# A change to a kernel

A Trainium2 kernel in raw Bass. Each change is traced through the code before it is run; then its result is given, and at the end why.

## The inputs

From the reference program:

~~~python
kernel_name = 'mk_xattn_ffn_d1_seqx_r8_8a40aa'
~~~

The reference program's inputs, by name, type and shape:

~~~text
x: float32 [4, 256, 128]
ctx_768: float32 [4, 256, 96]
L0_xattn_q_w: float32 [128, 128]
L0_xattn_q_b: float32 [128]
L0_xattn_kv_w: float32 [96, 256]
L0_xattn_kv_b: float32 [256]
L0_xattn_proj_w: float32 [128, 128]
L0_xattn_proj_b: float32 [128]
L0_ffn_ln1_w: float32 [128]
L0_ffn_ln2_w: float32 [128]
L0_ffn_Wq: float32 [128, 128]
L0_ffn_bq: float32 [128]
L0_ffn_Wk: float32 [128, 32]
L0_ffn_bk: float32 [32]
L0_ffn_Wv: float32 [128, 32]
L0_ffn_bv: float32 [32]
L0_ffn_qn_w: float32 [8]
L0_ffn_kn_w: float32 [8]
L0_ffn_Wg: float32 [8, 8]
L0_ffn_bg: float32 [8]
L0_ffn_Wo: float32 [128, 128]
L0_ffn_bo: float32 [128]
L0_ffn_Wr: float32 [128, 8]
L0_ffn_br: float32 [8]
L0_ffn_W1: float32 [8, 128, 512]
L0_ffn_b1: float32 [8, 512]
L0_ffn_W2: float32 [8, 256, 128]
L0_ffn_b2: float32 [8, 128]
~~~

## The kernel

This version passes the check below. Parts that the changes do not touch are left out, as marked.

~~~python
import numpy as np
import concourse.bass as bass
from concourse import mybir
from contextlib import ExitStack
B, T, C = 4, 256, 128
CD = 96
H, HD = 16, 8
G = 4
E, HID = 8, 256
P = 128
TT = T // P
NT = B * TT
QKV = C + 2 * G * HD
NPART = 3
ROWS = NPART * NPART * HD
KROWS = 96
RING = 3
PRING = 4
# ... lines 19 to 30 stand in the diff
    ctx = ExitStack()
    with ctx:
        def sb(name, shape, dt=fp32):
            return ctx.enter_context(nc.sbuf_tensor(name, shape, dt))
        def ps(name, cols):
            return ctx.enter_context(nc.psum_tensor(name, [P, cols], fp32))
        def sem(name):
            return ctx.enter_context(nc.semaphore(name))
        X = sb("X", [P, NT, C])
        CT = sb("CT", [CD, B * T])
        COL = sb("COL", [P, NCOL])
        ROW = sb("ROW", [P, NROW])
        WQ, WK, WV = sb("WQ", [C, C]), sb("WK", [CD, C]), sb("WV", [CD, C])
        WP, WQKV = sb("WP", [C, C]), sb("WQKV", [C, QKV])
# ... lines 45 to 51 stand in the diff
        TRIB = sb("TRIB", [P, 4, P], bf16)
        ROPE = sb("ROPE", [P, TT, 2, HD])
        REV = sb("REV", [P, E])
        NEGHALF = sb("NEGHALF", [P, 64])
# ... lines 56 to 66 stand in the diff
        XN = sb("XN", [P, TT, C])
# ... lines 68 to 78 left out
        EX = [sb(f"EX{i}", [P, 4 * T]) for i in range(PRING)]
# ... lines 80 to 96 left out
        QN = sb("QN", [P, TT, NH2 * HD])
# ... lines 98 to 127 stand in the diff
        pool_step = sem("pool_step")
        act_step = sem("act_step")
        scores = sem("scores")
        probs = sem("probs")
        masked = sem("masked")
        pv = sem("pv")
        mx_scores = sem("mx_scores")
        mx_taken = sem("mx_taken")
# ... lines 136 to 153 left out
        o_sb = sem("o_sb")
# ... lines 155 to 175 left out
        xp = sem("xp")
        ss3 = sem("ss3")
        rstd3 = sem("rstd3")
        h2 = sem("h2")
        h2_t = sem("h2_t")
        h2t = sem("h2t")
        lg_ps = sem("lg_ps")
# ... lines 183 to 191 stand in the diff
        def has(i, n=NE):
# ... lines 193 to 195 left out
        BOTH = {"o_sb": 1, "o_t": 2, "on_t": 3}
        def at(step, k, i):
            for table, first, n in ((AT1, 0, B), (AT2, B, B), (BOTH, 0, NE)):
# ... lines 199 to 204 stand in the diff
            if e < B:
                u, q, half = k // 4, k // 2 % 2, k % 2
                return range(4 * u + 2 * half, 4 * u + 2 * half + 2), q, T
# ... lines 208 to 211 left out
        def banks_before(e):
            return sum(nbanks(i) for i in range(e))
# ... lines 214 to 216 left out
        def _(sp):
# ... lines 218 to 228 left out
            def stack(e):
# ... lines 230 to 239 left out
                sp.dma_start(QA[e % RING][0:ROWS, :, :].rearrange("p h t -> p (h t)"),
                             q_rows[e].rearrange("i j (d h) t -> (i j d) (h t)", h=H)).then_inc(stacked[e % RING], 16)
                sp.wait_ge(k_out, 16 * NPART * (e + 1))
                sp.dma_start(KA[e % RING][0:ROWS, 0:nk, :].rearrange("p h t -> p (h t)"),
                             k_e.rearrange("i j (d h) t -> (i j d) (h t)", h=nk)).then_inc(stacked[e % RING], 16)
            for k in range(SLOTS):
                if has(k, B):
# ... lines 247 to 258 stand in the diff
            def link(ins):
                n[0] += 1
                ins.then_inc(pool_step, 1)
                pool.wait_ge(pool_step, n[0])
# ... lines 263 to 293 left out
            pool.wait_ge(ld["tri"], 16)
            for j in range(4):
                pool.tensor_copy(TRIB[:, j, :], TRI[:, :]).then_inc(cst, 1)
            pool.wait_ge(ld["x0"], 16)
            pool.wait_ge(ld["x1"], 16)
# ... lines 299 to 306 stand in the diff
                    pool.wait_ge(hz, b)
# ... lines 308 to 317 stand in the diff
                pool.wait_ge(qkvs, b + 1)
# ... lines 319 to 322 left out
                if b >= RING:
                    pool.wait_ge(pv, BEATS * (B + b - RING + 1))
# ... lines 325 to 329 left out
            def rms3(b):
# ... lines 331 to 333 left out
                rsqrt(SS3[:, 1, :], SS3[:, 0, :], TT, 1.0 / C, 1e-6).then_inc(rstd3, 1)
            def causal(e, i):
                u, kt = i // 2, i % 2
                w = T if kt == 0 else P
                g = BEATS * e + i
                pool.wait_ge(probs, g + 1)
# ... lines 340 to 345 stand in the diff
                        ln1_rstd(k)
                    if B <= k - 2 < NE:
# ... lines 348 to 357 left out
                    if b is not None:
                        ln2_rstd(b)
# ... lines 360 to 368 stand in the diff
            def link(ins):
                n[0] += 1
                ins.then_inc(act_step, 1)
                act.wait_ge(act_step, n[0])
            act.dma_start(ID[:, :], ident).then_inc(ld["id"], 16)
            act.dma_start(WQ[:, :], wq).then_inc(ld["wqk"], 16)
            act.dma_start(ROW[:, :], rows.broadcast_to([P, NROW])).then_inc(ld["rows"], 16)
            act.dma_start(TRI[:, :], tri).then_inc(ld["tri"], 16)
            act.dma_start(WP[:, :], wp).then_inc(ld["wp"], 16)
            act.dma_start(WQKV[:, :], wqkv).then_inc(ld["wqkv"], 16)
            act.dma_start(ROPE[:, :, :, :], rope).then_inc(ld["rope"], 16)
            act.dma_start(WG[:, :], wg).then_inc(ld["wg"], 16)
# ... lines 381 to 387 stand in the diff
                if e:
                    act.wait_ge(q_out, 16 * NPART * e)
                    act.wait_ge(k_out, 16 * NPART * e)
                act.wait_ge(qkf, e + 1)
# ... lines 392 to 397 stand in the diff
                    act.wait_ge(part1, e)
            for k in range(SLOTS):
                for i in range(BEATS):
# ... lines 401 to 413 left out
                    if i == 1 and has(k, B):
# ... lines 415 to 419 left out
                        act.activation(QKF[:, 1, :], MS[:, T:2 * T], ACT.Identity,
                                       bias=COL[:, C_KB:C_KB + 1]).then_inc(qkf, 1)
# ... lines 422 to 429 left out
                    if b is not None:
# ... lines 431 to 433 left out
                        act.activation(QKF[0:G * HD, 1, :], MS[0:G * HD, T:2 * T], ACT.Copy,
                                       scale=COL[0:G * HD, C_KN:C_KN + 1]).then_inc(qkf, 1)
                        split(b + 4)
                    b = at("wo", k, i)
                    if b is not None:
                        act.wait_ge(xp, b + 1)
# ... lines 440 to 452 stand in the diff
                        act.wait_ge(pv, BEATS * (b + 1))
                        if b:
                            act.wait_ge(o_t, b)
                        act.activation(OS[:, :], O[:, :], ACT.Copy).then_inc(o_sb, 1)
                    b = at("on_t", k, i)
                    if b is not None:
# ... lines 459 to 464 left out
                        act.activation(ONT[:, :], MS[:, 0:T], ACT.Copy).then_inc(ont, 1)
                    b = at("gate", k, i)
                    if b is not None:
# ... lines 468 to 473 stand in the diff
                        if k > 1:
                            act.wait_ge(m_rows[(k - 2) % RING], 32 * ring_uses(k - 2))
                        act.activation(MTS[:, :], MSB[0:2 * TT * H, 0:P], ACT.Copy).then_inc(mts, 1)
                        act.wait_ge(mts, k)
                        for part in range(2):
# ... lines 479 to 495 stand in the diff
            def link(ins):
                n[0] += 1
                ins.then_inc(dve_step, 1)
                dve.wait_ge(dve_step, n[0])
# ... lines 500 to 506 left out
            def maxima(e, k):
# ... lines 508 to 512 left out
                dve.tensor_reduce(out=NEGM[:, q, heads[0]:heads[-1] + 1],
                                  in_=MX[g % 2][:, 0:len(heads) * w].rearrange("p (h t) -> p h t", t=w),
                                  axis=AX.X, op=ALU.max, negate=True).then_inc(mx_taken, 1)
            def values(b):
# ... lines 517 to 521 left out
                for s in range(2):
                    for t in range(TT):
                        last = dve.tensor_tensor(
                            VA[b % RING][:, t, :, 8 * s:8 * s + 8]
                            .rearrange("p (r s j) c -> p r s j c", s=2, j=4)[:, :, s, :, :],
                            MS[:, C * t:C * t + C].rearrange("p (r s j c) -> p r s j c", s=2, j=4, c=HD)[:, :, s, :, :],
# ... lines 528 to 533 stand in the diff
                        b = k
# ... lines 535 to 537 left out
                        statistics(X[:, TT * b:TT * b + TT, :], ST, MV1).then_inc(mv1, 1)
# ... lines 539 to 553 left out
                    if b is not None:
# ... lines 555 to 572 left out
                        dve.tensor_reduce(out=SSQ[:, :], in_=SQ[:, :, :].rearrange("p t (c h) -> p t h c", c=HD),
                                          axis=AX.X, op=ALU.add).then_inc(ssq, 1)
# ... lines 575 to 589 left out
                        dve.tensor_tensor(QN[:, :, C:C + G * HD].rearrange("p t (c h) -> p t c h", c=HD),
                                          ROT[:, :, :, H:NH2],
                                          rq_[:, :, None, H:NH2].broadcast_to([P, TT, HD, G]), ALU.mult).then_inc(qn, 1)
                    b = at("wo", k, i)
                    if b is not None:
                        dve.wait_ge(wo_ps, b + 1)
                        dve.wait_ge(z_ready, b + 1)
                        if b:
# ... lines 598 to 612 stand in the diff
                        dve.wait_ge(lg_ps, b + 1)
                        link(dve.tensor_tensor(LG[:, :, :], MS[:, 0:TT * E].rearrange("p (t e) -> p t e", t=TT),
                                               ROW[:, None, R_BR:R_BR + E].broadcast_to([P, TT, E]), ALU.add))
# ... lines 616 to 657 left out
                    if b is not None:
# ... lines 659 to 661 left out
                        dve.scalar_tensor_tensor(GT[:, :], TH[:, :], 1.0, ONT[:, :], ALU.add, ALU.mult)                            .then_inc(gated, 1)
                    if i == 6 and has(k - 1):
                        dve.wait_ge(mx_taken, banks_before(k))
                        if k > 1:
                            dve.wait_ge(m_t, k - 1)
# ... lines 667 to 702 stand in the diff
            def take_misc(reader, count):
# ... lines 704 to 706 left out
            def mm(out_, lhsT, rhs, start=True, stop=True, **kw):
                return nc.tensor.matmul(out_, lhsT, rhs, start=start, stop=stop, **kw)
            def transposes(done, src, w=C):
                for t in range(TT):
                    last = nc.tensor.transpose(MS[:, P * t:P * t + P], src[:, t, :], ID[:, :])
                last.then_inc(done, 1)
# ... lines 713 to 753 left out
            def pv_beat(e, i):
# ... lines 755 to 766 left out
                else:
                    pe.wait_ge(masked, g - BEATS * B + 1)
                w, q0 = (T, 0) if e < B or kt == 0 else (P, P)
                for j in range(4):
                    V_ = VA[e % RING][:, kt, 4 * u + j, :] if e < B else VB[(e - B) % RING][:, kt, u, :]
                    last = mm(O[32 * j:32 * j + 32, T * r + q0:T * r + q0 + w], V_,
# ... lines 773 to 778 stand in the diff
                    steps = ([lambda: score_beat(k - 2, i)] if has(k - 2) else []) \
                        + ([lambda: pv_beat(g // BEATS, g % BEATS)] if 0 <= g < BEATS * NE else [])
# ... lines 781 to 829 left out
                    b = at("wo", k, i)
                    if b is not None:
# ... lines 832 to 838 stand in the diff
                    b = at("h2_t", k, i)
# ... lines 840 to 846 stand in the diff
                            pe.wait_ge(ld["wr"], 16)
# ... lines 848 to 854 stand in the diff
                        take_misc(on, b + 1)
                        pe.wait_ge(o_sb, b + 1)
# ... lines 857 to 879 left out
                    if b is not None:
# ... lines 881 to 884 left out
                        mm(MS[:, 0:T], WG[:, :], ONT[:, :]).then_inc(gate_ps, 1)
                    if i == 6 and has(k - 1):
                        take_misc(mts, k)
                        pe.wait_ge(mhl, k)
                        if k == 1:
# ... lines 890 to 939 stand in the diff
    c, s = np.cos(f).astype(np.float32), np.sin(f).astype(np.float32)
    return np.stack([np.concatenate([c, c], 1), np.concatenate([-s, s], 1)], 1)
def layout(x, ctx_768, L0_xattn_q_w, L0_xattn_q_b, L0_xattn_kv_w, L0_xattn_kv_b, L0_xattn_proj_w,
# ... lines 943 to 955 left out
    cols = np.zeros((P, NCOL), f)
    cols[:, C_QB] = flat(by_column(L0_xattn_q_b))
    cols[:, C_KB] = flat(by_column(L0_xattn_kv_b[:C]))
    cols[:, C_LN1] = L0_ffn_ln1_w
    cols[:, C_LN2] = L0_ffn_ln2_w
# ... lines 961 to 967 stand in the diff
    for h in range(H):
        wg[HD * h:HD * h + HD, HD * h:HD * h + HD] = L0_ffn_Wg
    ii = np.arange(P)
    d = {
# ... lines 972 to 975 left out
        "wp": by_quadrant(L0_xattn_proj_w),
        "wqkv": joint(L0_ffn_Wq, L0_ffn_Wk, L0_ffn_Wv),
# ... lines 978 to 988 stand in the diff
    return {k: np.ascontiguousarray(v) for k, v in d.items()}
def program(nc, shapes):
    aps = [nc.dram_tensor(f"in_{k}", s, d, kind="ExternalInput").ap() for k, s, d in shapes]
    bf16 = mybir.dt.bfloat16
# ... lines 993 to 1000 stand in the diff
    arrays = layout(**{k: np.asarray(v) for k, v in inputs.items()})
# ... lines 1002 to 1005 left out
~~~

## The check

Each version is built for the chip and then run in the instruction-level simulator with its race detector on. The run must end, and the outputs must be finite and agree with the reference within bounds. A version can fail by a data race, a semaphore race, a deadlock, NaN or inf, wrong values, a read of memory that it has not written, or a refusal by the build. The simulator fills memory that was never written with NaN and refuses most reads of bytes that still belong to an earlier tile. The race detector takes semaphore waits and drains, with what follows from them, as order. Queue order serves between TensorE's matmuls and transposes, except in the row-tile case below; on another engine it does not order a compute instruction's write after an earlier compute instruction's read, whatever the distance. It also counts as data races, when nothing orders them, two engines on one PSUM bank and 32-partition quadrant, reads included; two matmuls from different row tiles of one tiling mode into one bank and quadrant; and two Pool instructions in which different Q7 cores both read or both write the same 16 partitions, the cores being counted from each operand's start partition. A wait on an engine's compute instruction covers its earlier compute instructions. Most reads of SBUF or PSUM bytes last written under another tensor's name are refused, padding included.

## Change 1, to the kernel above

~~~diff
--- before.py
+++ after.py
@@ -19,12 +19,20 @@
 UNITS, BEATS = 4, 8
 SCALE = HD ** -0.5
 NEWTON = 3
-C_QB, C_KB, C_LN1, C_LN2, C_QN, C_KN, C_BG, C_B1 = 0, 1, 2, 3, 4, 5, 6, 7
-NCOL = C_B1 + E * 4
+GROUPS = 2
+GT_ = NT // GROUPS
+ET = GT_ + E - 1
+NET = GROUPS * ET
+BIAS = 2 * HID + C
+SKIP = 1 << 20
+C_QB, C_KB, C_LN1, C_LN2, C_QN, C_KN, C_BG, C_P = 0, 1, 2, 3, 4, 5, 6, 7
+NCOL = C_P + 1
+N_I, N_IP, N_BEF = 0, P, 2 * P
+NNUM = N_BEF + E * E
 R_VB, R_PB, R_BQKV, R_BO, R_BR = 0, C, 2 * C, 2 * C + QKV, 3 * C + QKV
 NROW = R_BR + E
-def tuned(nc, x, ctxT, cols, rows, wq, wk, wv, wp, wqkv, wg, wo, wr, w1, w2, b2, ident, tri, rope,
-          revs, ones_row, zero_row, q_rows, k_rows, k2_rows, out):
+def tuned(nc, x, ctxT, cols, rows, wq, wk, wv, wp, wqkv, wg, wo, wr, w1, w2, bias, ident, tri, rope,
+          revs, numbers, ones_row, zero_row, q_rows, k_rows, k2_rows, h_rows, out):
     i32 = mybir.dt.int32
     fp32, bf16 = mybir.dt.float32, mybir.dt.bfloat16
     ALU, ACT, AX = mybir.AluOpType, mybir.ActivationFunctionType, mybir.AxisListType
@@ -45,7 +53,9 @@
         WG, WO, WR = sb("WG", [C, C]), sb("WO", [C, C]), sb("WR", [C, E])
         W1 = sb("W1", [C, E, 2 * HID])
         W2 = sb("W2", [P, E, 2, C])
-        B2 = sb("B2", [E, C])
+        BF = sb("BF", [E, BIAS])
+        BPT = sb("BPT", [E, NPART, BIAS], bf16)
+        BROW = sb("BROW", [KROWS, E * BIAS], bf16)
         ID = sb("ID", [P, P])
         IDB = sb("IDB", [P, P], bf16)
         TRI = sb("TRI", [P, P])
@@ -56,11 +66,14 @@
         QBS = sb("QBS", [P, 1])
         QNS = sb("QNS", [P, 1])
         BGH = sb("BGH", [P, 1])
+        NUM = sb("NUM", [P, NNUM])
+        BEFB = sb("BEFB", [P, P], bf16)
+        ONEB = sb("ONEB", [P, P], bf16)
         XB = sb("XB", [P, NT, C])
         X1 = sb("X1", [P, NT, C])
-        Z = sb("Z", [P, NT, C])
+        Z = sb("Z", [P, TT, C])
         ZB = sb("ZB", [P, NT, C])
-        RR = sb("RR", [P, NT, C])
+        HR = sb("HR", [P, NT, 2, C])
         MV1 = sb("MV1", [P, TT, 2])
         ST = sb("ST", [P, TT, 6])
         SM1 = sb("SM1", [P, 8, TT])
@@ -98,30 +111,48 @@
         TH = sb("TH", [C, T])
         GT = sb("GT", [C, T])
         XP = sb("XP", [P, TT, C])
-        SQX = sb("SQX", [P, TT, C])
         SS3 = sb("SS3", [P, 4, TT])
-        H2 = sb("H2", [P, TT, C])
-        H2T = sb("H2T", [C, B * T])
+        H2T = sb("H2T", [C, T])
         LG = sb("LG", [P, TT, E])
         MXL = sb("MXL", [P, 2, TT])
         EQ = sb("EQ", [P, TT, E])
-        OH = sb("OH", [P, NT, E])
-        OHT = sb("OHT", [E, B * T])
-        SG = [sb(f"SG{i}", [P, 4 * P]) for i in range(2)]
-        AC = [sb(f"AC{i}", [P, 2, 4 * P]) for i in range(2)]
+        OH = sb("OH", [P, NT, E], bf16)
+        CNT = sb("CNT", [P, E])
+        OVER = sb("OVER", [P, E, GT_])
+        TILES = sb("TILES", [P, E])
+        BEFT = sb("BEFT", [P, E, E])
+        FIRST = sb("FIRST", [P, E])
+        AFTER = sb("AFTER", [P, ET, E - 1])
+        EJ = sb("EJ", [P, ET])
+        EJI = [sb(f"EJI{i}", [1, ET], i32) for i in range(GROUPS)]
+        PICK = sb("PICK", [P, 2, GT_, E])
+        RANK = sb("RANK", [P, 2, GT_])
+        PAST = sb("PAST", [P, GT_, GT_ - 1])
+        SLOT = sb("SLOT", [P, 3, GT_])
+        INROW = sb("INROW", [P, GT_, P], bf16)
+        INTILE = sb("INTILE", [P, GT_, 3, ET], bf16)
+        IDS = sb("IDS", [P, 3, ET])
+        IDF = sb("IDF", [P, 2, ET])
+        IDX = [sb(f"IDX{i}", [P, 2, ET], mybir.dt.uint32) for i in range(GROUPS)]
+        GR = sb("GR", [P, ET, 2 * C])
+        HJ = [sb(f"HJ{i}", [C, P]) for i in range(2)]
+        TJ = [sb(f"TJ{i}", [P, HID]) for i in range(2)]
+        AJ = [sb(f"AJ{i}", [P, HID]) for i in range(2)]
+        AT = [sb(f"AT{i}", [P, HID]) for i in range(2)]
         S = [ps(f"S{i}", 1024) for i in range(2)]
         MXX = ps("MXX", 1024)
         MX = [MXX[:, 512 * i:512 * i + 512] for i in range(2)]
         O = ps("O", 512)
         MS = ps("MS", 512)
         MSB = MS[:, :].bitcast(bf16)
-        OHP = O[:, :]
-        U = [S[0], S[1], MXX]
-        Y = [O, MS]
+        U = [S[0][:, 512 * i:512 * i + 512] for i in range(2)]
+        TRJ, TA = S[1][:, 0:P], S[1][:, 512:512 + HID]
+        Y = O[:, 0:C]
         ld = {k: sem(f"ld_{k}") for k in ("x0", "x1", "ctx", "cols", "rows", "id", "wqk", "wv", "wp", "wqkv",
-                                          "tri", "rope", "wg", "wo", "wr", "w1", "w2", "b2", "rev", "pad")}
+                                          "tri", "rope", "wg", "wo", "wr", "w1", "w2", "bias", "rev", "num", "pad")}
         cst = sem("constants_ready")
-        ocst = sem("scaled_wo_ready")
+        route_cst = sem("route_cst")
+        bias_rows = sem("bias_rows")
         xb_ready = sem("xb_ready")
         va_zero = sem("va_zero")
         dve_step = sem("dve_step")
@@ -183,9 +214,23 @@
         oh = sem("oh")
         z_ready = sem("z_ready")
         rr = sem("rr")
-        oh_t, oht = sem("oh_t"), sem("oht")
-        u_ps, sg, ac, y_ps, acc = sem("u_ps"), sem("sg"), sem("ac"), sem("y_ps"), sem("acc")
-        yb_ps, acc0, stored = sem("yb_ps"), sem("acc0"), sem("stored")
+        h_stored = [sem(f"h_stored{b}") for b in range(B)]
+        ranks = sem("ranks")
+        experts_of = sem("experts_of")
+        places = sem("places")
+        ids = sem("ids")
+        idx = sem("idx")
+        gathered = [sem(f"gathered{j}") for j in range(ET)]
+        tr_ps = sem("tr_ps")
+        hj = sem("hj")
+        u_ps = sem("u_ps")
+        tj = sem("tj")
+        aj = sem("aj")
+        ta_ps = sem("ta_ps")
+        at_sb = sem("at_sb")
+        y_ps = sem("y_ps")
+        done = sem("done")
+        scattered = sem("scattered")
         block = ctx.enter_context(nc.Block())
         NE = 2 * B
         SLOTS = NE + 4
@@ -199,6 +244,27 @@
                 if step in table:
                     b, beat = divmod(BEATS * (k - 3 - first) + i - table[step], BEATS)
                     return b if beat == 0 and has(b, n) else None
+        ROUTE = (9 * BEATS + 3, 11 * BEATS + 2)
+        START = (10 * BEATS, 11 * BEATS + 5)
+        GATHER_LAG = 3
+        LAST = SLOTS * BEATS
+        def routing(k, i, lag=0):
+            for g in range(GROUPS):
+                if BEATS * k + i == ROUTE[g] + lag:
+                    return g
+            return None
+        def expert_steps(k, i):
+            now = BEATS * k + i
+            if now < LAST:
+                return [(g, now - START[g]) for g in range(GROUPS) if -1 <= now - START[g] < ET + 3]
+            return [(g, s) for g in range(GROUPS) for s in range(-1, ET + 3) if START[g] + s >= LAST]
+        def rows_of(n, lo, hi):
+            if n < ET:
+                return GR[:, n, lo:hi]
+            j = n - ET
+            return EX[j // 4][:, 2 * C * (j % 4) + lo:2 * C * (j % 4) + hi]
+        def has_tile(j):
+            return 0 <= j < ET
         def nbanks(e):
             return 16 if e < B else 12
         def bank_of(e, k):
@@ -247,12 +313,14 @@
                     stack(k)
                 if B <= k < NE:
                     stack(k)
-            for hf in range(2):
-                sp.wait_ge(acc, (hf + 1) * E)
-                for t in range(4):
-                    n = 4 * hf + t
-                    sp.dma_start(out[n], RR[:, n, :]).then_inc(stored, 16)
-            sp.wait_ge(stored, 16 * NT)
+            for b in range(B):
+                sp.wait_ge(h2, b + 1)
+                sp.wait_ge(rr, b + 1)
+                at_row = T * (b % (B // GROUPS))
+                sp.dma_start(h_rows[b // (B // GROUPS)][at_row:at_row + T].rearrange("(t p) c -> p t c", p=P),
+                             HR[:, TT * b:TT * b + TT, :, :].rearrange("p t a c -> p t (a c)"))\
+                    .then_inc(h_stored[b], 16)
+            sp.wait_ge(scattered, 16 * NET)
         @block.gpsimd
         def _(pool):
             n = [0]
@@ -299,8 +367,18 @@
             pool.wait_ge(ld["rows"], 16)
             pool.tensor_tensor(XB[:, :, :], X[:, :, :],
                                ROW[:, None, R_PB:R_PB + C].broadcast_to([P, NT, C]), ALU.add).then_inc(xb_ready, 1)
-            pool.wait_ge(ld["wo"], 16)
-            pool.tensor_scalar(WO[:, :], WO[:, :], 0.5, None, ALU.mult).then_inc(ocst, 1)
+            pool.tensor_scalar(BEFB[:, :], TRI[:, :], -1.0, 1.0, ALU.mult, ALU.min).then_inc(route_cst, 1)
+            pool.memset(ONEB[:, :], 1.0).then_inc(route_cst, 1)
+            def bias_parts():
+                link(pool.memset(BROW[:, :], 0.0))
+                pool.wait_ge(ld["bias"], 16)
+                link(pool.tensor_scalar(BF[:, 2 * HID:BIAS], BF[:, 2 * HID:BIAS], 2.0, None, ALU.mult))
+                link(pool.tensor_copy(BPT[:, 0, :], BF[:, :]))
+                link(pool.tensor_tensor(BF[:, :], BF[:, :], BPT[:, 0, :], ALU.subtract))
+                link(pool.tensor_copy(BPT[:, 1, :], BF[:, :]))
+                link(pool.tensor_tensor(BPT[:, 2, :], BF[:, :], BPT[:, 1, :], ALU.subtract))
+                for c in range(NPART):
+                    pool.dma_start(BROW[c:c + 1, :], BPT[:, c, :]).then_inc(bias_rows, 16)
             def ln2_rstd(b):
                 pool.wait_ge(mv2, b + 1)
                 if b:
@@ -308,10 +386,12 @@
                 pool.tensor_tensor(SM2[:, 2:4, :], SM2[:, 0:2, :],
                                    NEGHALF[:, 0:2 * TT].rearrange("p (a t) -> p a t", a=2), ALU.pow).then_inc(rstd2, 1)
                 pool.wait_ge(rstd2, b + 1)
+                if b:
+                    pool.wait_ge(z_ready, b)
                 for t in range(TT):
-                    link(pool.tensor_scalar(Z[:, TT * b + t, :], X1[:, TT * b + t, :],
+                    link(pool.tensor_scalar(Z[:, t, :], X1[:, TT * b + t, :],
                                             MV2[:, t, 0:1], SM2[:, 2, t:t + 1], ALU.subtract, ALU.mult))
-                pool.tensor_tensor(ZB[:, TT * b:TT * b + TT, :], Z[:, TT * b:TT * b + TT, :],
+                pool.tensor_tensor(ZB[:, TT * b:TT * b + TT, :], Z[:, :, :],
                                    ROW[:, None, R_BO:R_BO + C].broadcast_to([P, TT, C]), ALU.add)\
                     .then_inc(z_ready, 1)
             def head_squares(b):
@@ -340,6 +420,26 @@
                 v = EX[g % PRING][:, 0:4 * w].rearrange("p (j t) -> p j t", j=4)[:, :, 0:P]
                 pool.affine_select(out=v, in_=v, pattern=[[0, 4], [1, P]], compare_op=ALU.is_ge, fill=0.0,
                                    base=0, channel_multiplier=-1).then_inc(masked, 1)
+            gathered_in_slots = [[] for _ in range(GROUPS)]
+            def gathers_at(g, n0):
+                js = [j for j in range(2 * n0, 2 * n0 + 2) if n0 >= 0 and has_tile(j)]
+                gathered_in_slots[g] += js
+                return js
+            def gather(g, j):
+                if j == 0:
+                    pool.wait_ge(idx, g + 1)
+                    if g:
+                        pool.wait_ge(pv, BEATS * NE)
+                    for b in range(B * g // GROUPS, B * (g + 1) // GROUPS):
+                        pool.wait_ge(h_stored[b], 16)
+                pool.indirect_dma_start(rows_of(ET * g + j, 0, 2 * C), None, h_rows[g],
+                                        bass.IndirectOffsetOnAxis(IDX[g][:, 0, j:j + 1], 0))\
+                    .then_inc(gathered[j], 16)
+            def scatter(g, j):
+                pool.wait_ge(done, ET * g + j + 1)
+                pool.indirect_dma_start(out, bass.IndirectOffsetOnAxis(IDX[g][:, 1, j:j + 1], 0),
+                                        rows_of(ET * g + j, C, 2 * C), None, bounds_check=B * T - 1, oob_is_err=False)\
+                    .then_inc(scattered, 16)
             for k in range(SLOTS):
                 for i in range(BEATS):
                     if i == 0 and has(k, B) and k:
@@ -360,9 +460,24 @@
                     b = at("wo", k, i)
                     if b is not None:
                         pool.wait_ge(xp, b + 1)
-                        pool.tensor_tensor(RR[:, TT * b:TT * b + TT, :], X1[:, TT * b:TT * b + TT, :],
+                        pool.tensor_tensor(HR[:, TT * b:TT * b + TT, 1, :], X1[:, TT * b:TT * b + TT, :],
                                            XP[:, :, :], ALU.add).then_inc(rr, 1)
                         rms3(b)
+                    if k == 2 and i == 4:
+                        bias_parts()
+                    for g in range(GROUPS):
+                        n0 = BEATS * k + i - ROUTE[g] - GATHER_LAG
+                        for j in gathers_at(g, n0):
+                            gather(g, j)
+                    for g, s in expert_steps(k, i):
+                        if has_tile(s - 3):
+                            scatter(g, s - 3)
+            for j in range(ET):
+                if j not in gathered_in_slots[GROUPS - 1]:
+                    gather(GROUPS - 1, j)
+            for g, s in expert_steps(SLOTS, 0):
+                if has_tile(s - 3):
+                    scatter(g, s - 3)
         @block.scalar
         def _(act):
             n = [0]
@@ -381,7 +496,8 @@
             act.dma_start(WO[:, :], wo).then_inc(ld["wo"], 16)
             act.dma_start(WR[:, :], wr).then_inc(ld["wr"], 16)
             act.dma_start(REV[:, :], revs.broadcast_to([P, E])).then_inc(ld["rev"], 16)
-            act.dma_start(B2[:, :], b2).then_inc(ld["b2"], 16)
+            act.dma_start(BF[:, :], bias).then_inc(ld["bias"], 16)
+            act.dma_start(NUM[:, :], numbers.broadcast_to([P, NNUM])).then_inc(ld["num"], 16)
             act.dma_start(W1[:, :, :], w1).then_inc(ld["w1"], 16)
             act.dma_start(W2[:, :, :, :], w2).then_inc(ld["w2"], 16)
             def split(e):
@@ -392,6 +508,20 @@
                 act.activation(PT[:, 0, :, :], QKF[:, :, :], ACT.Copy).then_inc(part1, 1)
                 act.wait_ge(rest1, e + 1)
                 act.activation(PT[:, 1, :, :], R1[:, :, :], ACT.Copy).then_inc(part2, 1)
+            def expert_step(g, s):
+                if has_tile(s + 1):
+                    n = ET * g + s + 1
+                    act.wait_ge(tr_ps, n + 1)
+                    if n >= 2:
+                        act.wait_ge(u_ps, n - 1)
+                    act.activation(HJ[n % 2][:, :], TRJ, ACT.Copy, scale=COL[:, C_LN2:C_LN2 + 1])\
+                        .then_inc(hj, 1)
+                if has_tile(s):
+                    n = ET * g + s
+                    act.wait_ge(u_ps, n + 1)
+                    if n >= 2:
+                        act.wait_ge(aj, n - 1)
+                    act.activation(TJ[n % 2][:, :], U[n % 2][:, HID:2 * HID], ACT.Tanh, scale=0.5).then_inc(tj, 1)
             def qkf_free(e):
                 if e:
                     act.wait_ge(rest1, e)
@@ -440,13 +570,15 @@
                         if b:
                             act.wait_ge(rstd3, b)
                         for t in range(TT):
-                            last = act.activation(SQX[:, t, :], XP[:, t, :], ACT.Square,
+                            last = act.activation(TH[:, P * t:P * t + P], XP[:, t, :], ACT.Square,
                                                   accum_out=SS3[:, 0, t:t + 1])
                         last.then_inc(ss3, 1)
                     b = at("h2_t", k, i)
                     if b is not None:
                         act.wait_ge(h2_t, b + 1)
-                        act.activation(H2T[:, T * b:T * b + T], MS[:, 0:T], ACT.Copy,
+                        if b:
+                            act.wait_ge(lg_ps, b)
+                        act.activation(H2T[:, :], MS[:, 0:T], ACT.Copy,
                                        scale=COL[:, C_LN2:C_LN2 + 1]).then_inc(h2t, 1)
                     b = at("o_sb", k, i)
                     if b is not None:
@@ -468,6 +600,7 @@
                         act.wait_ge(gate_ps, b + 1)
                         if b:
                             act.wait_ge(gated, b)
+                            act.wait_ge(ss3, b)
                         act.activation(TH[:, :], MS[:, 0:T], ACT.Tanh, bias=BGH[:, :], scale=0.5).then_inc(th, 1)
                     if i == 6 and has(k - 1):
                         act.wait_ge(m_t, k)
@@ -479,17 +612,10 @@
                             r = ROWS + part
                             act.dma_start(QA[(k - 1) % RING][r:r + 1, :, :].rearrange("p h (q t) -> p (h q) t", q=TT),
                                           MTS[part * TT * H:(part + 1) * TT * H, :]).then_inc(m_rows[(k - 1) % RING], 16)
-            for hf in range(2):
-                act.wait_ge(oh_t, hf + 1)
-                act.activation(OHT[:, 4 * P * hf:4 * P * hf + 4 * P], OHP[0:E, :], ACT.Copy).then_inc(oht, 1)
-                for e in range(E):
-                    for c in range(2):
-                        m = 2 * (E * hf + e) + c
-                        act.wait_ge(u_ps, m + 1)
-                        if m >= 2:
-                            act.wait_ge(ac, m - 1)
-                        act.activation(SG[m % 2][:, :], U[m % 3][:, 512:1024], ACT.Sigmoid,
-                                       bias=COL[:, C_B1 + 4 * e + 2 + c:C_B1 + 4 * e + 3 + c]).then_inc(sg, 1)
+                    for g, s in expert_steps(k, i):
+                        expert_step(g, s)
+            for g, s in expert_steps(SLOTS, 0):
+                expert_step(g, s)
         @block.vector
         def _(dve):
             n = [0]
@@ -528,6 +654,73 @@
                             ROW[:, R_VB:R_VB + C].rearrange("p (r s j c) -> p r s j c", s=2, j=4, c=HD)[:, :, s, :, :],
                             ALU.add)
                 last.then_inc(va, 1)
+            def total(out_, in_):
+                return dve.tensor_reduce(out=out_, in_=in_, axis=AX.X, op=ALU.add)
+            def route(g):
+                oh_ = OH[:, GT_ * g:GT_ * g + GT_, :]
+                number = NUM[:, N_I:N_I + P]
+                if g == 0:
+                    dve.wait_ge(ld["num"], 16)
+                dve.wait_ge(ranks, g + 1)
+                if g:
+                    dve.wait_ge(ids, g)
+                dve.tensor_tensor(PICK[:, 0, :, :], MX[0][:, 0:GT_ * E].rearrange("p (t e) -> p t e", e=E), oh_,
+                                  ALU.mult)
+                link(dve.tensor_scalar(CNT[:, :], MX[0][:, GT_ * E:GT_ * E + E], 1.0 / P, None, ALU.mult))
+                link(dve.tensor_tensor(OVER[:, :, :], CNT[:, :, None].broadcast_to([P, E, GT_]),
+                                       number[:, None, 0:GT_].broadcast_to([P, E, GT_]), ALU.is_gt))
+                link(total(TILES[:, :], OVER[:, :, :]))
+                link(dve.tensor_tensor(BEFT[:, :, :],
+                                       NUM[:, N_BEF:N_BEF + E * E].rearrange("p (e f) -> p e f", e=E),
+                                       TILES[:, None, :].broadcast_to([P, E, E]), ALU.mult))
+                link(total(FIRST[:, :], BEFT[:, :, :]))
+                dve.tensor_tensor(PICK[:, 1, :, :], oh_, FIRST[:, None, :].broadcast_to([P, GT_, E]), ALU.mult)
+                link(dve.tensor_tensor(AFTER[:, :, :], number[:, 0:ET, None].broadcast_to([P, ET, E - 1]),
+                                       FIRST[:, None, 1:E].broadcast_to([P, ET, E - 1]), ALU.is_ge))
+                total(EJ[:, :], AFTER[:, :, :])
+                link(total(RANK[:, :, :], PICK[:, :, :, :]))
+                dve.tensor_copy(EJI[g][:, :], EJ[0:1, :]).then_inc(experts_of, 1)
+                link(dve.tensor_scalar(SLOT[:, 0, :], RANK[:, 0, :], 1.0 / P, None, ALU.mult))
+                link(dve.tensor_tensor(PAST[:, :, :], SLOT[:, 0, :, None].broadcast_to([P, GT_, GT_ - 1]),
+                                       number[:, None, 1:GT_].broadcast_to([P, GT_, GT_ - 1]), ALU.is_ge))
+                link(total(SLOT[:, 1, :], PAST[:, :, :]))
+                dve.tensor_tensor(SLOT[:, 2, :], SLOT[:, 0, :], SLOT[:, 1, :], ALU.subtract)
+                link(dve.tensor_tensor(RANK[:, 1, :], RANK[:, 1, :], SLOT[:, 1, :], ALU.add))
+                dve.tensor_tensor(INROW[:, :, :], NUM[:, None, N_IP:N_IP + P].broadcast_to([P, GT_, P]),
+                                  SLOT[:, 2, :, None].broadcast_to([P, GT_, P]), ALU.is_equal)
+                link(dve.tensor_tensor(INTILE[:, :, 0, :], number[:, None, 0:ET].broadcast_to([P, GT_, ET]),
+                                       RANK[:, 1, :, None].broadcast_to([P, GT_, ET]), ALU.is_equal))
+                dve.tensor_scalar(INTILE[:, :, 1, :], INTILE[:, :, 0, :], COL[:, C_P:C_P + 1], None, ALU.mult)
+                dve.tensor_tensor(INTILE[:, :, 2, :], INTILE[:, :, 0, :],
+                                  number[:, 0:GT_, None].broadcast_to([P, GT_, ET]), ALU.mult)\
+                    .then_inc(places, 1)
+            def indices(g):
+                dve.wait_ge(ids, g + 1)
+                link(dve.tensor_copy(IDS[:, :, :], MX[1][:, 0:3 * ET].rearrange("p (a j) -> p a j", a=3)))
+                link(dve.scalar_tensor_tensor(IDF[:, 0, :], IDS[:, 2, :], float(P), IDS[:, 1, :], ALU.mult, ALU.add))
+                link(dve.scalar_tensor_tensor(IDF[:, 1, :], IDS[:, 0, :], float(P * GT_ * g - SKIP), IDF[:, 0, :],
+                                              ALU.mult, ALU.add))
+                dve.tensor_copy(IDX[g][:, 0, :], IDF[:, 0, :])
+                dve.tensor_scalar(IDX[g][:, 1, :], IDF[:, 1, :], float(SKIP), None, ALU.add).then_inc(idx, 1)
+            def expert_step(g, s):
+                if has_tile(s):
+                    n = ET * g + s
+                    dve.wait_ge(tj, n + 1)
+                    if n >= 2:
+                        dve.wait_ge(ta_ps, n - 1)
+                    dve.scalar_tensor_tensor(AJ[n % 2][:, :], TJ[n % 2][:, :], 1.0, U[n % 2][:, 0:HID],
+                                             ALU.add, ALU.mult).then_inc(aj, 1)
+                if has_tile(s - 1):
+                    n = ET * g + s - 1
+                    dve.wait_ge(ta_ps, n + 1)
+                    if n >= 2:
+                        dve.wait_ge(y_ps, n - 1)
+                    dve.tensor_copy(AT[n % 2][:, :], TA).then_inc(at_sb, 1)
+                if has_tile(s - 2):
+                    n = ET * g + s - 2
+                    dve.wait_ge(y_ps, n + 1)
+                    dve.scalar_tensor_tensor(rows_of(n, C, 2 * C), Y, 0.5, rows_of(n, C, 2 * C),
+                                             ALU.mult, ALU.add).then_inc(done, 1)
             for k in range(SLOTS):
                 for i in range(BEATS):
                     if i == 0 and has(k, B):
@@ -598,15 +791,13 @@
                             dve.wait_ge(h2, b)
                             dve.wait_ge(rr, b)
                             dve.wait_ge(ss3, b)
-                        dve.tensor_tensor(XP[:, :, :], MS[:, 0:T].rearrange("p (t c) -> p t c", t=TT),
-                                          ZB[:, TT * b:TT * b + TT, :], ALU.add).then_inc(xp, 1)
+                        dve.scalar_tensor_tensor(XP[:, :, :], MS[:, 0:T].rearrange("p (t c) -> p t c", t=TT), 0.5,
+                                                 ZB[:, TT * b:TT * b + TT, :], ALU.mult, ALU.add).then_inc(xp, 1)
                     b = at("h2", k, i)
                     if b is not None:
                         dve.wait_ge(rstd3, b + 1)
-                        if b:
-                            dve.wait_ge(h2_t, b)
                         for t in range(TT):
-                            last = dve.tensor_scalar(H2[:, t, :], XP[:, t, :], SS3[:, 1, t:t + 1], None, ALU.mult)
+                            last = dve.tensor_scalar(HR[:, TT * b + t, 0, :], XP[:, t, :], SS3[:, 1, t:t + 1], None, ALU.mult)
                         last.then_inc(h2, 1)
                     b = at("router", k, i)
                     if b is not None:
@@ -667,36 +858,16 @@
                         link(dve.tensor_copy(MHL[:, 0, :, :], NEGM[:, :, :].rearrange("p q h -> p h q")))
                         dve.tensor_tensor(MHL[:, 1, :, :], NEGM[:, :, :].rearrange("p q h -> p h q"), MHL[:, 0, :, :],
                                           ALU.subtract)                            .then_inc(mhl, 1)
-            nacc = 0
-            for hf in range(2):
-                def combine(e):
-                    dve.wait_ge(y_ps, E * hf + e + 1)
-                    for t in range(4):
-                        r = RR[:, 4 * hf + t, :]
-                        last = dve.scalar_tensor_tensor(r, Y[e % 2][:, C * t:C * t + C],
-                                                        OH[:, 4 * hf + t, e:e + 1], r, ALU.mult, ALU.add)
-                    last.then_inc(acc, 1)
-                dve.wait_ge(yb_ps, hf + 1)
-                dve.wait_ge(rr, B)
-                dve.tensor_tensor(RR[:, 4 * hf:4 * hf + 4, :], RR[:, 4 * hf:4 * hf + 4, :],
-                                  Y[1][:, :].rearrange("p (t c) -> p t c", t=4), ALU.add).then_inc(acc0, 1)
-                for e in range(E):
-                    for c in range(2):
-                        m = 2 * (E * hf + e) + c
-                        dve.wait_ge(sg, m + 1)
-                        if e >= 2 or hf:
-                            dve.wait_ge(y_ps, E * hf + e - 1)
-                        dve.scalar_tensor_tensor(AC[e % 2][:, c, :], U[m % 3][:, 0:512],
-                                                 COL[:, C_B1 + 4 * e + c:C_B1 + 4 * e + 1 + c], SG[m % 2][:, :],
-                                                 ALU.add, ALU.mult).then_inc(ac, 1)
-                    if e == 0:
-                        dve.wait_ge(acc0, hf + 1)
-                    if e:
-                        if e > 1:
-                            dve.wait_ge(acc, E * hf + e - 1)
-                        combine(e - 1)
-                dve.wait_ge(acc, E * hf + E - 1)
-                combine(E - 1)
+                    g = routing(k, i)
+                    if g is not None:
+                        route(g)
+                    g = routing(k, i, 2)
+                    if g is not None:
+                        indices(g)
+                    for g, s in expert_steps(k, i):
+                        expert_step(g, s)
+            for g, s in expert_steps(SLOTS, 0):
+                expert_step(g, s)
         @block.tensor
         def _(pe):
             last_reader = [None]
@@ -773,6 +944,85 @@
                               EX[g % PRING][:, w * j:w * j + w], start=s == 0 and kt == 0, stop=s == 1 and kt == 1,
                               tile_position=(0, 32 * j), skip_group_check=True)
                 last.then_inc(pv, 1)
+            def rank_tokens(g):
+                if g == 0:
+                    pe.wait_ge(route_cst, 2)
+                    pe.wait_ge(mx_taken, banks_before(NE))
+                else:
+                    pe.wait_ge(places, g)
+                pe.wait_ge(oh, B * (g + 1) // GROUPS)
+                rank = MX[0][:, 0:GT_ * E].rearrange("p (t e) -> p t e", e=E)
+                mm(rank, BEFB[:, :], OH[:, GT_ * g:GT_ * g + GT_, :], stop=False, skip_group_check=True)
+                for t in range(GT_):
+                    oh_ = OH[:, GT_ * g + t:GT_ * g + t + 1, :]
+                    if t < GT_ - 1:
+                        later = GT_ - 1 - t
+                        mm(rank[:, t + 1:GT_, :], ONEB[:, :], oh_.broadcast_to([P, later, E]), start=False,
+                           skip_group_check=True)
+                    last = mm(MX[0][:, GT_ * E:GT_ * E + E], ONEB[:, :], oh_[:, 0, :], start=False,
+                              skip_group_check=True)
+                last.then_inc(ranks, 1)
+            def name_slots(g):
+                pe.wait_ge(places, g + 1)
+                if g:
+                    pe.wait_ge(idx, g)
+                for t in range(GT_):
+                    last = mm(MX[1][:, 0:3 * ET], INROW[:, t, :], INTILE[:, t, :, :].rearrange("p a j -> p (a j)"),
+                              start=t == 0, stop=t == GT_ - 1)
+                last.then_inc(ids, 1)
+            expert = {}
+            def load_expert(g, j):
+                if j == 0:
+                    pe.wait_ge(experts_of, g + 1)
+                expert[ET * g + j] = pe.value_load(EJI[g][0:1, j:j + 1], min_val=0, max_val=E - 1)
+            W1F = W1[:, :, :].rearrange("p e f -> p (e f)")
+            W2F = W2[:, :, :, :].rearrange("p e k c -> p (e k c)")
+            def expert_step(g, s):
+                if s == -1:
+                    load_expert(g, 0)
+                    load_expert(g, 1)
+                    if g == 0:
+                        pe.wait_ge(ld["w1"], 16)
+                        pe.wait_ge(ld["w2"], 16)
+                        pe.wait_ge(bias_rows, 16 * NPART)
+                        pe.wait_ge(probs, BEATS * NE)
+                if has_tile(s + 2) and s >= 0:
+                    load_expert(g, s + 2)
+                if has_tile(s + 1):
+                    n = ET * g + s + 1
+                    pe.wait_ge(gathered[s + 1], 16 * (g + 1))
+                    if n:
+                        pe.wait_ge(hj, n)
+                    nc.tensor.transpose(TRJ, rows_of(n, 0, C), ID[:, :]).then_inc(tr_ps, 1)
+                if has_tile(s):
+                    n = ET * g + s
+                    pe.wait_ge(hj, n + 1)
+                    if n >= 2:
+                        pe.wait_ge(aj, n - 1)
+                    mm(U[n % 2], ONEB[0:KROWS, :], BROW[:, bass.ds(expert[n] * BIAS, 2 * HID)], stop=False)
+                    mm(U[n % 2], HJ[n % 2][:, :], W1F[:, bass.ds(expert[n] * (2 * HID), 2 * HID)], start=False)\
+                        .then_inc(u_ps, 1)
+                if has_tile(s - 1):
+                    n = ET * g + s - 1
+                    pe.wait_ge(aj, n + 1)
+                    if n:
+                        pe.wait_ge(at_sb, n)
+                    for c in range(2):
+                        last = nc.tensor.transpose(TA[:, P * c:P * c + P], AJ[n % 2][:, P * c:P * c + P],
+                                                   ID[:, :])
+                    last.then_inc(ta_ps, 1)
+                if has_tile(s - 2):
+                    n = ET * g + s - 2
+                    pe.wait_ge(at_sb, n + 1)
+                    if n:
+                        pe.wait_ge(done, n)
+                    else:
+                        pe.wait_ge(o_sb, NE)
+                    mm(Y, ONEB[0:KROWS, :], BROW[:, bass.ds(expert[n] * BIAS + 2 * HID, C)], stop=False)
+                    for c in range(2):
+                        last = mm(Y, AT[n % 2][:, P * c:P * c + P],
+                                  W2F[:, bass.ds(expert[n] * (2 * C) + C * c, C)], start=False, stop=c == 1)
+                    last.then_inc(y_ps, 1)
             for k in range(SLOTS):
                 for i in range(BEATS):
                     g = BEATS * (k - 2) + i - 2
@@ -832,7 +1082,7 @@
                         take_misc(xp, b + 1)
                         pe.wait_ge(gated, b + 1)
                         if b == 0:
-                            pe.wait_ge(ocst, 1)
+                            pe.wait_ge(ld["wo"], 16)
                         for t in range(TT):
                             last = mm(MS[:, C * t:C * t + C], GT[:, P * t:P * t + P], WO[:, :])
                         last.then_inc(wo_ps, 1)
@@ -840,7 +1090,7 @@
                     if b is not None:
                         take_misc(h2t, b + 1)
                         pe.wait_ge(h2, b + 1)
-                        transposes(h2_t, H2)
+                        transposes(h2_t, HR[:, TT * b:TT * b + TT, 0, :])
                     b = at("router", k, i)
                     if b is not None:
                         if b == 0:
@@ -848,7 +1098,7 @@
                         take_misc(oh, b + 1)
                         pe.wait_ge(h2t, b + 1)
                         for t in range(TT):
-                            last = mm(MS[:, E * t:E * t + E], H2T[:, T * b + P * t:T * b + P * t + P], WR[:, :])
+                            last = mm(MS[:, E * t:E * t + E], H2T[:, P * t:P * t + P], WR[:, :])
                         last.then_inc(lg_ps, 1)
                     b = at("o_t", k, i)
                     if b is not None:
@@ -890,50 +1140,18 @@
                             pe.wait_ge(cst, 4)
                         nc.tensor.transpose(MSB[0:2 * TT * H, 0:P], MHL[:, :, :, :].rearrange("p a h t -> p (a h t)"),
                                             IDB[:, :]).then_inc(m_t, 1)
-            pe.wait_ge(oh, B)
-            pe.wait_ge(ld["w1"], 16)
-            pe.wait_ge(ld["w2"], 16)
-            pe.wait_ge(ld["b2"], 16)
-            def outer(hf, e):
-                pe.wait_ge(ac, 2 * (E * hf + e) + 2)
-                yn = E * hf + e
-                if e >= 2:
-                    pe.wait_ge(acc, yn - 1)
-                elif hf:
-                    pe.wait_ge(acc, E * hf)
-                    pe.wait_ge(acc0, hf + 1)
-                elif e == 1:
-                    pe.wait_ge(acc0, 1)
-                for t in range(4):
-                    for c in range(2):
-                        last = mm(Y[e % 2][:, C * t:C * t + C], AC[e % 2][:, c, P * t:P * t + P], W2[:, e, c, :],
-                                  start=c == 0, stop=c == 1)
-                last.then_inc(y_ps, 1)
-            for hf in range(2):
-                if hf:
-                    pe.wait_ge(acc, E * hf)
-                for t in range(4):
-                    last = nc.tensor.transpose(OHP[0:E, P * t:P * t + P], OH[:, 4 * hf + t, :], ID[:, :])
-                last.then_inc(oh_t, 1)
-                pe.wait_ge(oht, hf + 1)
-                for t in range(4):
-                    last = mm(Y[1][:, C * t:C * t + C], OHT[:, 4 * P * hf + P * t:4 * P * hf + P * t + P], B2[:, :])
-                last.then_inc(yb_ps, 1)
-                for e in range(E):
-                    for c in range(2):
-                        m = 2 * (E * hf + e) + c
-                        if m >= 3:
-                            pe.wait_ge(ac, m - 2)
-                        for half in range(2):
-                            f = HID * half + P * c
-                            last = mm(U[m % 3][:, 512 * half:512 * half + 512], W1[:, e, f:f + P],
-                                      H2T[:, 512 * hf:512 * hf + 512])
-                        last.then_inc(u_ps, 1)
-                    if e:
-                        outer(hf, e - 1)
-                outer(hf, E - 1)
-_INS = ("x", "ctxT", "cols", "rows", "wq", "wk", "wv", "wp", "wqkv", "wg", "wo", "wr", "w1", "w2", "b2",
-        "ident", "tri", "rope", "revs", "ones_row", "zero_row")
+                    g = routing(k, i)
+                    if g is not None:
+                        rank_tokens(g)
+                    g = routing(k, i, 1)
+                    if g is not None:
+                        name_slots(g)
+                    for g, s in expert_steps(k, i):
+                        expert_step(g, s)
+            for g, s in expert_steps(SLOTS, 0):
+                expert_step(g, s)
+_INS = ("x", "ctxT", "cols", "rows", "wq", "wk", "wv", "wp", "wqkv", "wg", "wo", "wr", "w1", "w2", "bias",
+        "ident", "tri", "rope", "revs", "numbers", "ones_row", "zero_row")
 def rope_table():
     inv = (1.0 / 10000.0 ** (np.arange(0, HD, 2, dtype=np.float32) / HD)).astype(np.float32)
     f = np.arange(T, dtype=np.float32)[:, None] * inv[None, :]
@@ -961,7 +1179,7 @@
     cols[:, C_QN] = np.repeat(L0_ffn_qn_w, H)
     cols[:G * HD, C_KN] = np.repeat(L0_ffn_kn_w, G)
     cols[:, C_BG] = np.tile(L0_ffn_bg, H)
-    cols[:, C_B1:] = np.asarray(L0_ffn_b1).reshape(E * 4, P).T
+    cols[:, C_P] = np.arange(P)
     rows = np.concatenate([L0_xattn_kv_b[C:], L0_xattn_proj_b, joint(L0_ffn_bq, L0_ffn_bk, L0_ffn_bv), L0_ffn_bo,
                            L0_ffn_br])[None, :].astype(f)
     wg = np.zeros((C, C), f)
@@ -978,11 +1196,12 @@
         "wg": wg, "wo": by_quadrant(L0_ffn_Wo), "wr": L0_ffn_Wr,
         "w1": np.asarray(L0_ffn_W1).transpose(1, 0, 2),
         "w2": np.asarray(L0_ffn_W2).reshape(E, 2, P, C).transpose(2, 0, 1, 3),
-        "b2": L0_ffn_b2,
+        "bias": np.concatenate([L0_ffn_b1, L0_ffn_b2], 1),
         "ident": np.eye(P, dtype=f),
         "tri": np.where(ii[None, :] > ii[:, None], -1e30, 0.0).astype(f),
         "rope": rope_table().reshape(TT, P, 2, HD).transpose(1, 0, 2, 3),
         "revs": np.arange(E, 0, -1, dtype=f)[None, :],
+        "numbers": np.concatenate([ii, ii / P, (ii[None, :E] < ii[:E, None]).ravel()]).astype(f)[None, :],
         "ones_row": np.full((1, H * T // 2), 0x3F803F80, np.uint32).view(f),
         "zero_row": np.zeros((1, H * T // 2), f),
     }
@@ -993,8 +1212,10 @@
     q_rows = nc.dram_tensor("q_rows", [2 * B, NPART, NPART, H * HD, T], bf16, kind="Internal").ap()
     k_rows = nc.dram_tensor("k_rows", [B, NPART, NPART, H * HD, T], bf16, kind="Internal").ap()
     k2_rows = nc.dram_tensor("k2_rows", [B, NPART, NPART, G * HD, T], bf16, kind="Internal").ap()
-    out = nc.dram_tensor("out_0", [NT, P, C], mybir.dt.float32, kind="ExternalOutput").ap()
-    tuned(nc, *aps, q_rows, k_rows, k2_rows, out)
+    h_rows = [nc.dram_tensor(f"h_rows{g}", [P * GT_, 2 * C], mybir.dt.float32, kind="Internal").ap()
+              for g in range(GROUPS)]
+    out = nc.dram_tensor("out_0", [B * T, C], mybir.dt.float32, kind="ExternalOutput").ap()
+    tuned(nc, *aps, q_rows, k_rows, k2_rows, h_rows, out)
 def kernel(**inputs):
     import concourse.bacc as bacc
     from concourse.bass_utils import run_bass_kernel_spmd
~~~

### Trace

1. The hunks in order.
   - Constants: GROUPS=2, GT_=4, ET=4+8-1=11, NET=22, BIAS=640, NCOL=8, NNUM=320.
   - SBUF: B2, RR, SQX, H2, OHT, SG and AC go. BF, BPT, BROW, NUM, BEFB, ONEB, HR, GR, HJ, TJ, AJ, AT and the routing tiles come. Z and H2T shrink, and OH becomes bf16.
   - PSUM views: U is the two banks of S[0], TRJ and TA are the two banks of S[1], and Y lies in O. MXX serves routing.
   - Semaphores: new chains for routing, gather, expert tiles and scatter.
   - SP stores HR to h_rows. Pool builds the bias rows, gathers and scatters. ACT, DVE and PE get `expert_step`. DVE gets `route` and `indices`; PE gets `rank_tokens` and `name_slots`.
   - WO loses its 0.5, SQX becomes TH, and the host tables change.

2. Bias rows. Every Pool write in `bias_parts` is linked: the memset of BROW[96, 5120], the doubling of BF[:, 512:640], then the three bf16 parts, with the subtract into BF between the first two. Each DMA is issued after the waits. Destination [1, 5120] and source [8, 640] both hold 5120 elements, and row c gets expert e at 640e. The Trainium skill does not say how the builder treats the differing shapes, so this stays a small risk. PE waits `bias_rows` at 48. Rows 3 to 95 are zero, so the ones-matmul over 96 rows adds only three parts.

3. Rank arithmetic. BEFB = min(-TRI, 1) is 1 for p < f, so the matmul counts earlier rows with the same expert. The first matmul has start and the CNT columns 32:40 do not. Are those columns stale? The Trainium skill's PSUM page says first_mm clears the written bits of the whole bank, so the first CNT matmul overwrites and the next three add. ONEB adds tile t to tiles t+1 to 3. CNT/128 > 0..3 gives ceil(count/128). For 512 tokens the sum is at most 4+7=11=ET. FIRST sums the experts f < e, and EJ is at most 7. For rank 130, SLOT0=1.015625, the floor is 1 and the fraction 2/128, which equals ii/P exactly.

4. Indices. INTILE holds 1, p and t, all exact in bf16. A filled slot gives 128t+p, and the output index is 1*(512g-2^20)+128t+p+2^20 = 512g+128t+p. An empty slot gathers row 0 and scatters to 2^20, beyond 1023, with `oob_is_err=False`. h_rows puts batch b at 256(b%2)+128t+p, the same numbering. All rows of GR, and of EX0 to EX2 in the columns that the tiles use, are filled by the gathers.

5. DVE hazards in `route`. The unlinked PICK[:,0] is covered by the following linked CNT, and PICK[:,1] by the linked AFTER. EJ is covered by the linked RANK before the EJI copy. SLOT2 is covered by the linked RANK1, and INTILE 1 and 2 read a linked INTILE 0. For g=1, `ids` at 1 frees INROW and INTILE. `rank_tokens(1)` waits `places` at 1, which covers the read of MX[0], and `name_slots(1)` waits `idx` at 1, which covers MX[1]. The first use waits `mx_taken` at 4*16+4*12=112. That count is already due on DVE at k=8, i=6.

6. Start of group 0. Beats: route 75, name_slots 76, indices 77, gathers 78 to 83, expert s=-1 at 79. Does s=-1 meet live scores? PE waits `probs` at 64 before touching S. Score beats end at k=9, i=7, the same beat and earlier in PE's order. ACT's exponential code is left out; its expert step is last in the beat. Pool at 78 waits idx and h_stored[0] and [1]. SP reaches those stores after its stacks, and stack 7 already precedes the scores of slot 9.

7. Tile pipeline, n=0, n=5, n=21. TRJ is rewritten after hj n, HJ after u_ps n-1, U after aj n-1, TJ after aj n-1, AJ after ta_ps n-1, TA after at_sb n, AT after y_ps n-1, Y after done n. For n=5 U[1] needs aj 4, which is tile 3, its last user. For n=0 Y waits o_sb 8; ACT does that at beat 81 and Y comes at 82. ACT's Tanh and DVE's product on one U bank are ordered by tj, and other pairs use separate banks. n=21 ends with done 22.

8. Overlap of groups. Group 0 ends at beat 93, s=13; group 1 has s=-1 at 92. At 92 PE finishes Y of tile 10, then blocks on gathered[0] at 32. Does Pool deadlock? Pool's scatter of tile 9 at 92 needs done 10, from beat 91. Its gather at 93 needs idx 2, which DVE gives at 92 before its expert steps. The pv wait is for 64, reached at beat 81. Beats 93 to 95 gather j=0..5, and the tail gathers 6 to 10 before any waiting scatter. Tail steps are s=3..13, so no tile is lost.

9. Shared counts. gathered[j] takes group 1's increments only after idx 2, hence after PE's beat-91 `name_slots`, which follows its last group-0 gather wait at beat 89. Only one DMA per j is then in flight. EX reuse for group 1 follows pv 64, under the same tensor name.

10. Reuse of TH. Square for b follows xp b+1, which follows wo_ps and gated b+1, so Tanh's data has been read. The next Tanh waits ss3 b. H2T is rewritten after lg_ps b, and Z after z_ready b. HR has a place for each batch, so the dropped h2_t wait is not needed. Any unprinted reader of Z by batch cannot be judged from here.

11. Values. WO's 0.5 now sits in the XP instruction. (tanh+1)*u halved at Y equals u*sigmoid, and doubled b2 halves back. W2F at 256e+128c and W1F at 512e match the layouts. rr waits xp, and SP waits both h2 and rr before storing.

12. Scatters write disjoint rows of `out`; SP waits 352=16*22. A detector that took each indexed write as the whole tensor would object, but the real rows differ. SBUF grows by some 20 KiB, and the full sum cannot be formed. The router offsets are also left out.

13. Forecast: no fault follows from the printed lines. The riskiest new access is group 1's gather into EX, closed by `pool.wait_ge(pv, BEATS * NE)`. What remains is the bias DMA's shape, the space total and the unseen beat offsets. A pass is expected.

Verdict before the run: it passes the check (chance of passing: 75 in 100).

### Result

The version passed the check.

## Why change 1 passed

A near version failed with a data race:

~~~text
PsumBankConflict: PSUM bank conflict (core 0): PE WRITE(S1) and the earlier Activation READ(S1) both use PSUM bank 3, partitions 0-31, and nothing orders them: the earlier instruction is Activation instruction #169 and engine PE is only synchronized with Activation instructions through #168.
Prior Instruction I-1035 : ACT Activation wait:S[tr_ps]>=1 out=[dt.float32@HJ0_set:[[128, 128], [1, 128]]] in=[dt.float32@S1_set+512:[[1024, 128], [1, 128]], 0, dt.float32@COL_set+3:[[8, 128], [1, 1]], 0] func=ActivationFunctionType.Copy  update:S[hj]++1
[cut]
~~~

From that version to this one (the hunks that bear on the fault; 8 others are left out):

~~~diff
--- before.py
+++ after.py
@@ -147,7 +147,6 @@
         MSB = MS[:, :].bitcast(bf16)
         U = [S[0][:, 512 * i:512 * i + 512] for i in range(2)]
-        TA = [S[1][:, HID * i:HID * i + HID] for i in range(2)]
-        TRJ = [S[1][:, 512 + P * i:512 + P * i + P] for i in range(2)]
-        Y = [S[1][:, 768 + C * i:768 + C * i + C] for i in range(2)]
+        TRJ, TA = S[1][:, 0:P], S[1][:, 512:512 + HID]
+        Y = O[:, 0:C]
         ld = {k: sem(f"ld_{k}") for k in ("x0", "x1", "ctx", "cols", "rows", "id", "wqk", "wv", "wp", "wqkv",
                                           "tri", "rope", "wg", "wo", "wr", "w1", "w2", "bias", "rev", "num", "pad")}
@@ -515,5 +515,5 @@
                     if n >= 2:
                         act.wait_ge(u_ps, n - 1)
-                    act.activation(HJ[n % 2][:, :], TRJ[n % 2], ACT.Copy, scale=COL[:, C_LN2:C_LN2 + 1])\
+                    act.activation(HJ[n % 2][:, :], TRJ, ACT.Copy, scale=COL[:, C_LN2:C_LN2 + 1])\
                         .then_inc(hj, 1)
                 if has_tile(s):
@@ -992,7 +992,7 @@
                     n = ET * g + s + 1
                     pe.wait_ge(gathered[s + 1], 16 * (g + 1))
-                    if n >= 2:
-                        pe.wait_ge(hj, n - 1)
-                    nc.tensor.transpose(TRJ[n % 2], rows_of(n, 0, C), ID[:, :]).then_inc(tr_ps, 1)
+                    if n:
+                        pe.wait_ge(hj, n)
+                    nc.tensor.transpose(TRJ, rows_of(n, 0, C), ID[:, :]).then_inc(tr_ps, 1)
                 if has_tile(s):
                     n = ET * g + s
~~~

Most at risk was the new expert pipeline, where PE, ACT and DVE work in a few PSUM banks. The checker's rule, stated under "The check" and on the Trainium skill's PSUM page, goes by bank and 32-partition quadrant, not by columns.

The near version put both `TRJ` halves, and `Y`, in the second bank of S[1]. At s=0 its PE issues the transpose of tile 1 before it waits `hj` for tile 0, and `if n >= 2: pe.wait_ge(hj, n - 1)` gives tile 1 no `hj` wait at all. ACT's copy of tile 0 may still be reading that bank.

The message fits: the ACT read is of `S1_set+512`, writes HJ0 and waits `tr_ps` at 1, so it is tile 0's copy. PE is synchronized only through Activation #168, one short of it. The PE instruction is not named; tile 1's transpose is the likely one.

Here `TRJ` is a single region in one bank and `TA` has the other. `if n: pe.wait_ge(hj, n)` makes every later transpose wait for the preceding copy. `TA` has `pe.wait_ge(at_sb, n)`. `Y` moved to O, under `done` n, with `o_sb` at 8 for the first tile.

On a chip. No chip run of this version is shown, and a pass in the simulator leaves that open.

The trace in hindsight. The forecast was right. Step 7 decided it: its list, "TRJ is rewritten after hj n" through "Y after done n", begins with the very wait, `hj` n, that the near version's printed lines lack. Recounted, beats 79, 81, 82, 92 and 93, the 112 of `mx_taken` and the 352 of `scattered` all hold.

Step 13 gave the EX gather as the riskiest access, though the near failure lay in the PSUM banks.

The pass settles for the check the doubts of step 2 (bias DMA shapes) and step 12 (space, indexed writes to `out`), and the unseen offsets and `Z` readers of steps 10 and 12. Step 6 left ACT's exponential code unseen.

To carry over. When a pipeline over PSUM gets double buffers, check which bank and quadrants each half occupies: two halves in one bank and quadrant still need the writing engine to wait for the other engine's latest read there, from the second tile on.
